# A change to a kernel

A Trainium2 kernel in Tile. Each change is traced through the code before it is run; then its result is given, and at the end why.

## The inputs

From the reference program:

~~~python
kernel_name = 'mk_prb_d2_jaxref_r4_6b225a'
~~~

The reference program's inputs, by name, type and shape:

~~~text
L0_attn_x: float32 [2, 2048, 256]
L0_attn_c_attn_w: float32 [256, 768]
L0_attn_c_attn_b: float32 [768]
L0_attn_c_proj_w: float32 [256, 256]
L0_attn_c_proj_b: float32 [256]
L0_ffn_ln_g: float32 [256]
L0_ffn_ln_b: float32 [256]
L0_ffn_abel_w: float32 [256, 256]
L0_ffn_abel_b: float32 [256]
L0_ffn_gate_w_moe: float32 [256, 8]
L0_ffn_gate_b_moe: float32 [8]
L0_ffn_w1: float32 [8, 256, 1024]
L0_ffn_b1: float32 [8, 1024]
L0_ffn_w2: float32 [8, 1024, 256]
L0_ffn_b2: float32 [8, 256]
L0_ffn_gens: float32 [3, 256, 256]
L0_ffn_mix_w: float32 [512, 1]
L0_ffn_mix_b: float32 [1]
L1_attn_in_proj_w: float32 [1024, 256]
L1_attn_conv_w: float32 [512, 1, 4]
L1_attn_conv_b: float32 [512]
L1_attn_x_proj_w: float32 [48, 512]
L1_attn_dt_proj_w: float32 [512, 16]
L1_attn_dt_proj_b: float32 [512]
L1_attn_A_log: float32 [512, 16]
L1_attn_D: float32 [512]
L1_attn_out_proj_w: float32 [256, 512]
L1_ffn_weight: float32 [256, 256]
L1_ffn_alpha: float32 [1]
L1_ffn_bias: float32 [256]
~~~

## The kernel

This version passes the check below. Parts that the changes do not touch are left out, as marked.

~~~python
from contextlib import ExitStack
import numpy as np
import concourse.bass as bass
import concourse.tile as tile
from concourse import mybir
from concourse.masks import make_identity
from concourse._compat import with_exitstack
F32 = mybir.dt.float32
AF = mybir.ActivationFunctionType
ALU = mybir.AluOpType
AX = mybir.AxisListType
PSUM = bass.MemoryType.PSUM
DRAM = bass.MemoryType.DRAM
P = 128
B = 2
S = 2048
D = 256
NT = B * S // P
TPB = S // P
CH = 512
H = 16
HS = 16
NG = 4
E = 8
# ... lines 25 to 27 left out
NB = DI // P
# ... lines 29 to 32 left out
BIG = 3.0e38
TERMS = 15
THETA = 2.0
SQUARINGS = 18
# ... lines 37 to 39 left out
def _place(table, sizes):
    at = 0
    for name, n in sizes:
        table[name] = (at, at + n)
        at += n
    return at
NCOLS = _place(
    _COLS,
    [
        ("bq", NG),
        ("bk", NG),
# ... lines 51 to 60 left out
NROWS = _place(
    _ROWS,
    [
        ("bv", D),
# ... lines 65 to 69 left out
        ("bias", D),
        ("abel_b", D),
        ("thr", SQUARINGS),
# ... lines 73 to 76 left out
def tile_model(ctx: ExitStack, tc: tile.TileContext, t, out):
    nc = tc.nc
    const = ctx.enter_context(tc.tile_pool(name="const", bufs=1))
# ... lines 80 to 83 left out
    def col(name):
        a, z = _COLS[name]
        return cols[:, a:z]
    def row(name):
        a, z = _ROWS[name]
        return rows[:, a:z]
    ident = const.tile([P, P], F32, name="ident")
    make_identity(nc, ident)
    ones = const.tile([P, P], F32, name="ones")
    nc.gpsimd.memset(ones, 1.0)
    xa = const.tile([P, NT, D], F32, name="xa")
    rot = const.tile([P, 2, D], F32, name="rot")
    def rstd_of(pool, mv, n, name):
        r = pool.tile([P, n], F32, tag="rstd", name=name)
        nc.vector.tensor_scalar(r, mv[:, :, 1], EPS, None, ALU.add)
        nc.scalar.activation(r, r, AF.Sqrt)
        nc.vector.reciprocal(r, r)
        return r
    def stats_of(pool, src, n, name):
        st = pool.tile([P, n, 6], F32, tag="st", name=f"st_{name}")
        mv = pool.tile([P, n, 2], F32, tag="mv", name=f"mv_{name}")
        for i in range(n):
            nc.vector.bn_stats(st[:, i, :], src[:, i, :])
            nc.vector.bn_aggr(mv[:, i, :], st[:, i, :])
        return mv
    def normalised(pool, src, mv, r, n, tag, name):
        y = pool.tile([P, n, D], F32, tag=tag, name=name)
        for i in range(n):
            nc.vector.tensor_scalar(
                y[:, i, :], src[:, i, :], mv[:, i, 0:1], r[:, i : i + 1], ALU.subtract, ALU.mult
            )
        return y
    x_tiles = t["x"].rearrange("(n p) d -> p n d", p=P)
# ... lines 117 to 124 stand in the diff
                name="pa_ps", bufs=4, space=PSUM
            ) as pa_ps:
                for c in range(NCH):
                    xg = xa[:, c * QT : (c + 1) * QT, :]
                    nc.sync.dma_start(xg, x_tiles[:, c * QT : (c + 1) * QT, :])
                for c in range(NCH):
                    xg = xa[:, c * QT : (c + 1) * QT, :]
                    mv = stats_of(pa, xg, QT, f"a{c}")
                    r = rstd_of(pa, mv, QT, f"ra{c}")
                    n1 = normalised(pa, xg, mv, r, QT, "n1", f"n1_{c}")
                    mv2 = stats_of(pa, n1, QT, f"b{c}")
                    r2 = rstd_of(pa, mv2, QT, f"rb{c}")
                    n2 = normalised(pa, n1, mv2, r2, QT, "n2", f"n2_{c}")
                    for k in range(2):
                        p1 = pa_ps.tile([P, CH], F32, tag="tr", name=f"p1_{c}_{k}")
                        p2 = pa_ps.tile([P, CH], F32, tag="tr", name=f"p2_{c}_{k}")
                        for i in range(QT):
                            ds = slice(k * P, (k + 1) * P)
                            nc.tensor.transpose(p1[:, i * P : (i + 1) * P], n1[:, i, ds], ident)
# ... lines 144 to 163 stand in the diff
    eye = pool.tile([P, 2, D], F32, tag="eye", bufs=1, name="eye")
    nc.gpsimd.memset(eye, 0.0)
    for k in range(2):
        nc.gpsimd.tensor_copy(eye[:, k, k * P : (k + 1) * P], ident)
    def product(lt, r, name):
        ps = ps_pool.tile([P, 2, D], F32, tag="misc", name=name)
        for m in range(2):
            for k in range(2):
                nc.tensor.matmul(
                    ps[:, m, :],
                    lhsT=lt[:, k, m * P : (m + 1) * P],
                    rhs=r[:, k, :],
                    start=(k == 0),
                    stop=(k == 1),
                )
        return ps
    def transposed(r, tag, bufs, name):
        ps = ps_pool.tile([P, 2, D], F32, tag="misc", name=f"{name}_ps")
        for m in range(2):
            for k in range(2):
                nc.tensor.transpose(
                    ps[:, k, m * P : (m + 1) * P], r[:, m, k * P : (k + 1) * P], ident
                )
        rt = pool.tile([P, 2, D], F32, tag=tag, bufs=bufs, name=name)
        nc.scalar.copy(rt, ps)
        return rt
    left = None
    for g in range(3):
        a = pool.tile([P, 2, D], F32, tag="ga", bufs=1, name=f"ga{g}")
        nc.sync.dma_start(a, t["gens"][g])
        at = pool.tile([P, 2, D], F32, tag="gat", bufs=1, name=f"gat{g}")
        nc.sync.dma_start(at, t["gens_t"][g])
        ab = pool.tile([P, 2, D], F32, tag="r", bufs=2, name=f"ab{g}")
        nc.scalar.activation(ab, a, AF.Abs)
        ps = ps_pool.tile([P, 2, D], F32, tag="misc", name=f"nrm{g}")
        for k in range(2):
            nc.tensor.matmul(ps[:, 0, :], lhsT=ones, rhs=ab[:, k, :], start=(k == 0), stop=(k == 1))
        norm = pool.tile([P, 1], F32, tag="norm", bufs=1, name=f"norm{g}")
        nc.vector.tensor_reduce(norm, ps[:, 0, :], AX.X, ALU.max)
        yield
        on = pool.tile([P, SQUARINGS], F32, tag="on", bufs=1, name=f"on{g}")
        nc.vector.tensor_scalar(on, row("thr"), norm, None, ALU.is_lt)
        off = pool.tile([P, SQUARINGS], F32, tag="off", bufs=1, name=f"off{g}")
        nc.vector.tensor_scalar(off, on, -0.5, 1.0, ALU.mult, ALU.add)
        down = pool.tile([P, SQUARINGS], F32, tag="down", bufs=1, name=f"down{g}")
        nc.vector.tensor_tensor_scan(down, off, off, 1.0, ALU.mult, ALU.bypass)
        scale = down[:, SQUARINGS - 1 : SQUARINGS]
        nc.vector.tensor_scalar(off, on, -1.0, 1.0, ALU.mult, ALU.add)
        fine = pool.tile([P, 2], F32, tag="fine", bufs=1, name=f"fine{g}")
        nc.vector.tensor_scalar(fine[:, 0:1], norm, NAN_NORM, None, ALU.is_lt)
        nc.vector.reciprocal(fine[:, 1:2], fine[:, 0:1])
        nc.vector.tensor_tensor(fine[:, 0:1], fine[:, 0:1], fine[:, 1:2], ALU.mult)
        nc.vector.tensor_tensor(on[:, 0:1], on[:, 0:1], fine[:, 0:1], ALU.mult)
        nc.vector.tensor_tensor(off[:, 0:1], off[:, 0:1], fine[:, 0:1], ALU.mult)
        yield
        nc.vector.tensor_scalar(at, at, scale, None, ALU.mult)
        nc.vector.tensor_scalar(a, a, scale, 1.0 / TERMS, ALU.mult, ALU.mult)
        r = pool.tile([P, 2, D], F32, tag="r", bufs=2, name=f"r{g}")
        nc.vector.tensor_tensor(r, a, eye, ALU.add)
        yield
        for k in range(TERMS - 1, 0, -1):
            ps = product(at, r, f"h{g}_{k}")
            r = pool.tile([P, 2, D], F32, tag="r", bufs=2, name=f"r{g}_{k}")
            nc.vector.scalar_tensor_tensor(r, ps, 1.0 / k, eye, ALU.mult, ALU.add)
            yield
        rt = transposed(r, "rt", 1, f"rt{g}")
        yield
        for i in range(SQUARINGS):
            j = SQUARINGS - 1 - i
            ps = product(rt, r, f"q{g}_{i}")
            keep = pool.tile([P, 2, D], F32, tag="ga", bufs=1, name=f"keep{g}_{i}")
            nc.scalar.activation(keep, r, AF.Copy, scale=off[:, j : j + 1])
            r = pool.tile([P, 2, D], F32, tag="r", bufs=2, name=f"r{g}_q{i}")
            nc.vector.scalar_tensor_tensor(r, ps, on[:, j : j + 1], keep, ALU.mult, ALU.add)
            yield
            if i < SQUARINGS - 1:
                rt = transposed(r, "rt", 1, f"rt{g}_{i}")
                yield
        if g == 0:
            left = transposed(r, "left", 1, "left0")
        elif g == 1:
            ps = product(r, left, "left1_ps")
            left = pool.tile([P, 2, D], F32, tag="left", bufs=1, name="left1")
            nc.scalar.copy(left, ps)
        else:
            ps = product(left, r, "rot_ps")
            nc.scalar.copy(rot, ps)
        yield
def attention(tc, t, col, row, ident, ones, xn1T, xa, rot):
# ... lines 253 to 454 stand in the diff
    QT = CH // P
    with ExitStack() as ctx:
        mp = ctx.enter_context(tc.tile_pool(name="mo", bufs=1))
        moeT = mp.tile([P, 2, B * S], F32, name="moeT")
        aw = mp.tile([P, 2, D], F32, name="aw")
        nc.sync.dma_start(aw, t["abel_w"])
        with ExitStack() as c1:
            gp = c1.enter_context(tc.tile_pool(name="mo_g", bufs=1))
            wp = c1.enter_context(tc.tile_pool(name="mo_w", bufs=2))
            hp = c1.enter_context(tc.tile_pool(name="mo_h", bufs=2))
            ps_h = c1.enter_context(tc.tile_pool(name="mo_ph", bufs=3, space=PSUM))
            ps_o = c1.enter_context(tc.tile_pool(name="mo_po", bufs=3, space=PSUM))
            ps_m = c1.enter_context(tc.tile_pool(name="mo_pm", bufs=2, space=PSUM))
            gw = gp.tile([P, 2, E], F32, name="gw")
            nc.sync.dma_start(gw, t["gate_w"])
            b2 = gp.tile([E, D], F32, name="b2")
            nc.sync.dma_start(b2, t["b2"])
            ps = ps_m.tile([P, NT, E], F32, tag="misc", name="lg_ps")
            for n in range(NT):
                for k in range(2):
                    nc.tensor.matmul(
                        ps[:, n, :],
                        lhsT=xn2T[:, k, n * P : (n + 1) * P],
                        rhs=gw[:, k, :],
                        start=(k == 0),
                        stop=(k == 1),
                    )
            full = [P, NT, E]
            lg = gp.tile(full, F32, name="lg")
            nc.vector.tensor_tensor(lg, ps, row("gate_b").unsqueeze(1).to_broadcast(full), ALU.add)
            iota = row("iota").unsqueeze(1).to_broadcast(full)
            late = gp.tile([P, E], F32, name="late")
            nc.vector.tensor_scalar(late, row("iota"), float(E), None, ALU.add)
            late = late.unsqueeze(1).to_broadcast(full)
            tmp = gp.tile(full, F32, name="tmp")
            best, picks = [], []
            for i in range(2):
                m = gp.tile([P, NT], F32, name=f"best{i}")
                nc.vector.tensor_reduce(m, lg, AX.X, ALU.max)
                nc.vector.tensor_tensor(
                    tmp, lg, m.unsqueeze(2).to_broadcast(full), ALU.is_equal
                )
                nc.vector.tensor_scalar(tmp, tmp, -float(E), None, ALU.mult)
                nc.vector.tensor_tensor(tmp, tmp, late, ALU.add)
                at = gp.tile([P, NT], F32, name=f"at{i}")
                nc.vector.tensor_reduce(at, tmp, AX.X, ALU.min)
                pick = gp.tile(full, F32, name=f"pick{i}")
                nc.vector.tensor_tensor(
                    pick, iota, at.unsqueeze(2).to_broadcast(full), ALU.is_equal
                )
                best.append(m)
                picks.append(pick)
                if i == 0:
                    nc.vector.tensor_scalar(tmp, pick, -BIG, None, ALU.mult)
                    nc.vector.tensor_tensor(lg, lg, tmp, ALU.add)
            w2nd = gp.tile([P, NT], F32, name="w2nd")
            nc.vector.tensor_tensor(w2nd, best[1], best[0], ALU.subtract)
            nc.scalar.activation(w2nd, w2nd, AF.Exp)
            w1st = gp.tile([P, NT], F32, name="w1st")
            nc.vector.tensor_scalar(w1st, w2nd, 1.0, None, ALU.add)
            nc.vector.reciprocal(w1st, w1st)
            nc.vector.tensor_tensor(w2nd, w2nd, w1st, ALU.mult)
            for pick, wt in zip(picks, (w1st, w2nd)):
                nc.vector.tensor_tensor(pick, pick, wt.unsqueeze(2).to_broadcast(full), ALU.mult)
            nc.vector.tensor_tensor(lg, picks[0], picks[1], ALU.add)
            wT = gp.tile([E, B * S], F32, name="wT")
            for c in range(NCH):
                ps = ps_m.tile([E, CH], F32, tag="misc", name=f"wT_{c}")
                for i in range(QT):
                    nc.tensor.transpose(ps[:, i * P : (i + 1) * P], lg[:, c * QT + i, :], ident)
# ... lines 525 to 527 left out
            nc.gpsimd.affine_select(
                out=one,
                in_=one,
                pattern=[[-1, E], [0, P]],
                compare_op=ALU.not_equal,
                fill=1.0,
                base=0,
                channel_multiplier=1,
            )
            for e in range(E):
# ... lines 538 to 541 left out
                for c in range(NCH):
                    cs = slice(c * CH, (c + 1) * CH)
                    hT = hp.tile([P, NF, CH], F32, tag="hT", name=f"hT_{e}_{c}")
                    for f in range(NF):
                        ph = ps_h.tile([P, CH], F32, tag="h", name=f"h_{e}_{c}_{f}")
                        for k in range(2):
                            nc.tensor.matmul(
                                ph,
                                lhsT=w1[:, k, f * P : (f + 1) * P],
                                rhs=xn2T[:, k, cs],
# ... lines 552 to 554 left out
                        nc.scalar.activation(
                            hT[:, f, :], ph, AF.Gelu, bias=col("b1")[:, e * NF + f : e * NF + f + 1]
                        )
                    pw = ps_m.tile([P, CH], F32, tag="misc", name=f"w_{e}_{c}")
                    nc.tensor.matmul(pw, lhsT=one[:, e, :], rhs=wT[:, cs], start=True, stop=True)
                    wb = hp.tile([P, CH], F32, tag="wb", name=f"wb_{e}_{c}")
                    nc.scalar.copy(wb, pw)
                    for d in range(2):
                        po = ps_o.tile([P, CH], F32, tag="o", name=f"o_{e}_{c}_{d}")
                        for f in range(NF):
                            nc.tensor.matmul(
                                po,
# ... lines 567 to 572 left out
                        nc.vector.tensor_tensor(ow, po, wb, ALU.mult)
                        if e == 0:
                            pb = ps_m.tile([P, CH], F32, tag="misc", name=f"b2_{c}_{d}")
                            nc.tensor.matmul(
                                pb, lhsT=b2[:, d * P : (d + 1) * P], rhs=wT[:, cs], start=True, stop=True
                            )
                            nc.vector.tensor_tensor(moeT[:, d, cs], ow, pb, ALU.add)
                        else:
                            nc.vector.tensor_tensor(moeT[:, d, cs], moeT[:, d, cs], ow, ALU.add)
        with ExitStack() as c2:
            fp = c2.enter_context(tc.tile_pool(name="mo_f", bufs=2))
            ps_f = c2.enter_context(tc.tile_pool(name="mo_pf", bufs=6, space=PSUM))
            W = 4
            for n0 in range(0, NT, W):
                both = fp.tile([P, W, 2, D], F32, tag="both", name=f"both_{n0}")
                for c in range(W // 2):
                    pa = ps_f.tile([P, 2, D], F32, tag="f", name=f"pa_{n0}_{c}")
                    pn = ps_f.tile([P, 2, D], F32, tag="f", name=f"pn_{n0}_{c}")
                    for i in range(2):
                        at = (n0 + 2 * c + i) * P
                        for k in range(2):
                            nc.tensor.matmul(
                                pa[:, i, :],
                                lhsT=xn2T[:, k, at : at + P],
# ... lines 597 to 600 left out
                        nc.tensor.matmul(
                            pa[:, i, :], lhsT=ones[0:1, :], rhs=row("abel_b")[0:1, :], start=False, stop=True
                        )
                        for k in range(2):
                            nc.tensor.matmul(
                                pn[:, i, :],
                                lhsT=moeT[:, k, at : at + P],
                                rhs=rot[:, k, :],
# ... lines 609 to 611 left out
                    nc.scalar.activation(both[:, 2 * c : 2 * c + 2, 0, :], pa, AF.Gelu)
                    nc.vector.tensor_copy(both[:, 2 * c : 2 * c + 2, 1, :], pn)
                mixed = fp.tile([P, W, 2 * D], F32, tag="mixed", name=f"mixed_{n0}")
                nc.vector.tensor_tensor(
                    mixed,
                    both.rearrange("p w s d -> p w (s d)"),
                    row("mix_w").unsqueeze(1).to_broadcast([P, W, 2 * D]),
                    ALU.mult,
                )
                g = fp.tile([P, W], F32, tag="g", name=f"g_{n0}")
                nc.vector.tensor_reduce(g, mixed, AX.X, ALU.add)
                nc.scalar.activation(g, g, AF.Sigmoid, bias=row("mix_b"))
                diff = fp.tile([P, W, D], F32, tag="diff", name=f"diff_{n0}")
                nc.gpsimd.tensor_tensor(diff, both[:, :, 1, :], both[:, :, 0, :], ALU.subtract)
                nc.vector.tensor_tensor(diff, diff, g.unsqueeze(2).to_broadcast([P, W, D]), ALU.mult)
                nc.gpsimd.tensor_tensor(diff, diff, both[:, :, 0, :], ALU.add)
                nc.vector.tensor_tensor(xa[:, n0 : n0 + W, :], xa[:, n0 : n0 + W, :], diff, ALU.add)
def state_space(tc, t, col, row, ident, ones, xa, out_tiles, stats_of, rstd_of):
    nc = tc.nc
    NC = S // CH
    QT = CH // P
    NPER = 2
    with ExitStack() as ctx:
        w = ctx.enter_context(tc.tile_pool(name="ss_w", bufs=1))
        one = ctx.enter_context(tc.tile_pool(name="ss_1", bufs=1))
        two = ctx.enter_context(tc.tile_pool(name="ss_2", bufs=2))
        bcp = ctx.enter_context(tc.tile_pool(name="ss_bc", bufs=2))
        wk = ctx.enter_context(tc.tile_pool(name="ss_k", bufs=5))
        dr = ctx.enter_context(tc.tile_pool(name="ss_d", bufs=2, space=DRAM))
        ps_y = ctx.enter_context(tc.tile_pool(name="ss_py", bufs=1, space=PSUM))
        ps_m = ctx.enter_context(tc.tile_pool(name="ss_pm", bufs=4, space=PSUM))
# ... lines 643 to 651 left out
        nc.scalar.activation(a_neg, col("a_log"), AF.Exp)
        nc.vector.tensor_scalar(a_neg, a_neg, -1.0, None, ALU.mult)
        wt = w.tile([P, 2, D], F32, name="wt")
        nc.sync.dma_start(wt, t["weight"])
        tern = w.tile([P, 2, D], F32, name="tern")
        nc.scalar.activation(tern, wt, AF.Abs)
        part = w.tile([P, 1], F32, name="part")
        nc.vector.tensor_reduce(part, tern, AX.XY, ALU.add)
        ps = ps_m.tile([P, 1], F32, tag="mm", name="absum")
        nc.tensor.matmul(ps, lhsT=ones, rhs=part, start=True, stop=True)
        lim = w.tile([P, 2], F32, name="lim")
        nc.vector.tensor_scalar(lim[:, 0:1], ps, 1.0 / (D * D), 0.7, ALU.mult, ALU.mult)
        nc.vector.tensor_scalar(lim[:, 1:2], lim[:, 0:1], -1.0, None, ALU.mult)
        nc.vector.tensor_scalar(tern, wt, lim[:, 0:1], None, ALU.is_gt)
        nc.vector.tensor_scalar(wt, wt, lim[:, 1:2], None, ALU.is_lt)
        nc.vector.tensor_tensor(tern, tern, wt, ALU.subtract)
        nc.vector.tensor_scalar(tern, tern, row("alpha"), None, ALU.mult)
        mvs, rs = [], []
        for c in range(NT // QT):
            mv = w.tile([P, QT, 2], F32, name=f"mv3_{c}")
            st = one.tile([P, QT, 6], F32, tag="st", bufs=2, name=f"st3_{c}")
            xg = xa[:, c * QT : (c + 1) * QT, :]
            for i in range(QT):
                nc.vector.bn_stats(st[:, i, :], xg[:, i, :])
                nc.vector.bn_aggr(mv[:, i, :], st[:, i, :])
            r = w.tile([P, QT], F32, name=f"r3_{c}")
            nc.vector.tensor_scalar(r, mv[:, :, 1], EPS, None, ALU.add)
            nc.scalar.activation(r, r, AF.Sqrt)
            nc.vector.reciprocal(r, r)
            mvs.append(mv)
            rs.append(r)
        carry, tail = [], []
        for b in range(B):
            cr = w.tile([P, DS, NB], F32, name=f"carry{b}")
            nc.gpsimd.memset(cr, 0.0)
            carry.append(cr)
            tl = w.tile([P, NB, DC - 1], F32, name=f"tail{b}")
            nc.gpsimd.memset(tl, 0.0)
            tail.append(tl)
        def work(name):
            return wk.tile([P, NB, CH], F32, tag="wk", name=name)
        for c in range(NC):
            for b in range(B):
                u = f"{b}_{c}"
                g = b * NC + c
                n0 = g * QT
                xg = xa[:, n0 : n0 + QT, :]
                n3 = one.tile([P, QT, D], F32, tag="n3", name=f"n3_{u}")
                for i in range(QT):
                    nc.vector.tensor_scalar(
# ... lines 702 to 706 left out
                        ALU.mult,
                    )
                nc.gpsimd.tensor_tensor(
                    xg, xg, row("bias").unsqueeze(1).to_broadcast([P, QT, D]), ALU.add
                )
                xnT = two.tile([P, 2, CH], F32, tag="xnT", name=f"xnT_{u}")
                for k in range(2):
                    ps = ps_m.tile([P, CH], F32, tag="mm", name=f"tr_{u}_{k}")
                    for i in range(QT):
                        nc.tensor.transpose(
                            ps[:, i * P : (i + 1) * P], n3[:, i, k * P : (k + 1) * P], ident
                        )
                    nc.scalar.copy(xnT[:, k, :], ps)
# ... lines 720 to 722 left out
                for m in range(2 * NB):
                    ps = ps_m.tile([P, CH], F32, tag="mm", name=f"in_{u}_{m}")
# ... lines 725 to 732 left out
                    if m < NB:
                        nc.scalar.copy(xr[:, m, DC - 1 :], ps)
# ... lines 735 to 737 left out
                for m in range(NB):
                    cw = col("conv_w")[:, m * DC : (m + 1) * DC]
                    nc.vector.tensor_scalar(
# ... lines 741 to 743 left out
                        col("conv_b")[:, m : m + 1],
                        ALU.mult,
                        ALU.add,
                    )
                    for k in range(1, DC):
                        nc.vector.scalar_tensor_tensor(
                            cv[:, m, :], xr[:, m, k : k + CH], cw[:, k : k + 1], cv[:, m, :], ALU.mult, ALU.add
# ... lines 751 to 754 left out
                ps = ps_m.tile([DR + 2 * DS, CH], F32, tag="mm", name=f"xp_{u}")
# ... lines 756 to 764 left out
                for m in range(NB):
                    ps = ps_m.tile([P, CH], F32, tag="mm", name=f"dt_{u}_{m}")
# ... lines 767 to 769 left out
                    nc.scalar.activation(
                        dt[:, m, :], ps, AF.Identity, bias=col("dt_b")[:, m : m + 1]
                    )
                s1, s2 = work(f"s1_{u}"), work(f"s2_{u}")
                nc.vector.scalar_tensor_tensor(s1, dt, -1.0, dt, ALU.mult, ALU.max)
                nc.scalar.activation(s1, s1, AF.Exp, scale=-1.0)
                nc.vector.tensor_scalar(s2, s1, 1.0, None, ALU.add)
# ... lines 777 to 779 left out
                nc.vector.scalar_tensor_tensor(dt, dt, 0.0, s2, ALU.max, ALU.add)
                dx = two.tile([P, NB, CH], F32, tag="dx", name=f"dx_{u}")
                nc.gpsimd.tensor_tensor(dx, dt, xs, ALU.mult)
                y = ps_y.tile([P, NB, CH], F32, tag="y", name=f"y_{u}")
                bc = None
                for n in range(DS):
# ... lines 786 to 794 left out
                    for m in range(NB):
                        nc.scalar.activation(
                            da[:, m, :], dt[:, m, :], AF.Exp, scale=a_neg[:, m * DS + n : m * DS + n + 1]
                        )
                    nc.vector.tensor_tensor(uh, dx, bc[:, 0, i : i + 1, :].to_broadcast(full), ALU.mult)
                    hh = work(f"hh_{u}_{n}")
                    for m in range(NB):
                        nc.vector.tensor_tensor_scan(
                            hh[:, m, :], da[:, m, :], uh[:, m, :], carry[b][:, n, m : m + 1], ALU.mult, ALU.add
                        )
                    nc.scalar.copy(carry[b][:, n, :], hh[:, :, CH - 1])
                    nc.gpsimd.tensor_tensor(hh, hh, bc[:, 1, i : i + 1, :].to_broadcast(full), ALU.mult)
                    for m in range(NB):
                        nc.tensor.matmul(
                            y[:, m, :], lhsT=ident, rhs=hh[:, m, :], start=(n == 0), stop=(n == DS - 1)
# ... lines 810 to 816 left out
                for h in range(2):
                    ps = ps_m.tile([P, 2, D], F32, tag="mm", name=f"out_{u}_{h}")
                    for i in range(2):
                        at = slice((2 * h + i) * P, (2 * h + i + 1) * P)
# ... lines 821 to 840 left out
def _layout(i):
# ... lines 842 to 844 left out
    qkv, qkv_b = f["L0_attn_c_attn_w"], f["L0_attn_c_attn_b"]
# ... lines 846 to 853 left out
    bk = spread(qkv_b[None, D : 2 * D]).reshape(NG, NG, 32)
# ... lines 855 to 909 left out
~~~

## The check

Each version is built for the chip and then run in the instruction-level simulator with its race detector on. The run must end, and the outputs must be finite and agree with the reference within bounds. A version can fail by a data race, a semaphore race, a deadlock, NaN or inf, wrong values, a read of memory that it has not written, or a refusal by the build. The simulator fills memory that was never written with NaN and refuses most reads of bytes that still belong to an earlier tile. Tile gives a tile its slot at its first write; tiles of one tag take their slots in the order in which the code first writes them, while other ready work may be reordered; a deadlock over slots is found when the kernel is built.

## Change 1, to the kernel above

~~~diff
--- before.py
+++ after.py
@@ -117,8 +117,8 @@
     out_tiles = out.rearrange("(n p) d -> p n d", p=P)
     QT = CH // P
     NCH = NT // QT
-    with tc.tile_pool(name="x2", bufs=1) as x2p:
-        xn2T = x2p.tile([P, 2, B * S], F32, name="xn2T")
+    with tc.tile_pool(name="x2", bufs=1, space=DRAM) as x2p:
+        xn2_d = x2p.tile([P, 2, B * S], F32, name="xn2_d")
         with tc.tile_pool(name="x1", bufs=1) as x1p:
             xn1T = x1p.tile([P, 2, B * S], F32, name="xn1T")
             with tc.tile_pool(name="pa", bufs=2) as pa, tc.tile_pool(
@@ -144,20 +144,27 @@
                             nc.tensor.transpose(p2[:, i * P : (i + 1) * P], n2[:, i, ds], ident)
                         cs = slice(c * CH, (c + 1) * CH)
                         nc.scalar.copy(xn1T[:, k, cs], p1)
+                        x2 = pa.tile([P, CH], F32, tag="x2", name=f"x2_{c}_{k}")
                         nc.vector.tensor_scalar(
-                            xn2T[:, k, cs],
+                            x2,
                             p2,
                             col("ln_g")[:, k : k + 1],
                             col("ln_b")[:, k : k + 1],
                             ALU.mult,
                             ALU.add,
                         )
+                        nc.sync.dma_start(xn2_d[:, k, cs], x2)
                     nc.gpsimd.tensor_tensor(xg, xg, n1, ALU.add)
                     nc.gpsimd.tensor_tensor(
                         xg, xg, row("b_proj").unsqueeze(1).to_broadcast([P, QT, D]), ALU.add
                     )
             attention(tc, t, col, row, ident, ones, xn1T, xa, rot)
-        experts(tc, t, col, row, ident, ones, xn2T, xa, rot)
+        with tc.tile_pool(name="x2s", bufs=1) as x2s:
+            xn2T = x2s.tile([P, 2, B * S], F32, name="xn2T")
+            for c in range(NCH):
+                cs = slice(c * CH, (c + 1) * CH)
+                nc.sync.dma_start(xn2T[:, :, cs], xn2_d[:, :, cs])
+            experts(tc, t, col, row, ident, ones, xn2T, xa, rot)
     state_space(tc, t, col, row, ident, ones, xa, out_tiles, stats_of, rstd_of)
 def exponentials(tc, t, row, ident, ones, pool, ps_pool, rot):
     nc = tc.nc
@@ -253,202 +260,292 @@
     nc = tc.nc
     NJ = S // CH
     QT = CH // P
+    HC = CH // 2
+    BF = mybir.dt.bfloat16
     with ExitStack() as ctx:
         w = ctx.enter_context(tc.tile_pool(name="at_w", bufs=1))
-        qkv = ctx.enter_context(tc.tile_pool(name="at_qkv", bufs=2))
+        qk = ctx.enter_context(tc.tile_pool(name="at_qk", bufs=3))
+        vp = ctx.enter_context(tc.tile_pool(name="at_v", bufs=2))
         pp = ctx.enter_context(tc.tile_pool(name="at_p", bufs=3))
         sm = ctx.enter_context(tc.tile_pool(name="at_s", bufs=2))
         ex = ctx.enter_context(tc.tile_pool(name="at_e", bufs=1))
-        ps_s = ctx.enter_context(tc.tile_pool(name="at_ps", bufs=2, space=PSUM))
-        ps_v = ctx.enter_context(tc.tile_pool(name="at_pv", bufs=2, space=PSUM))
-        ps_m = ctx.enter_context(tc.tile_pool(name="at_pm", bufs=2, space=PSUM))
+        ps_s = ctx.enter_context(tc.tile_pool(name="at_ps", bufs=3, space=PSUM))
+        ps_v = ctx.enter_context(tc.tile_pool(name="at_pv", bufs=1, space=PSUM))
+        ps_m = ctx.enter_context(tc.tile_pool(name="at_pm", bufs=1, space=PSUM))
         wq = w.tile([P, 2, NG, P], F32, name="wq")
         nc.sync.dma_start(wq, t["wq"])
         wk = w.tile([P, 2, NG, P], F32, name="wk")
         nc.sync.dma_start(wk, t["wk"])
         wv = w.tile([P, 2, D], F32, name="wv")
         nc.sync.dma_start(wv, t["wv"])
-        wo = w.tile([P, NG, D], F32, name="wo")
-        nc.sync.dma_start(wo, t["w_proj"])
-        mask = w.tile([P, P], F32, name="mask")
-        nc.gpsimd.memset(mask, 0.0)
-        nc.gpsimd.affine_select(
-            out=mask,
-            in_=mask,
-            pattern=[[-1, P]],
-            compare_op=ALU.is_ge,
-            fill=-BIG / 10,
-            base=0,
-            channel_multiplier=1,
-        )
-        sums = w.tile([P, NG, 32], F32, name="sums")
-        nc.gpsimd.memset(sums, 0.0)
-        nc.gpsimd.affine_select(
-            out=sums,
-            in_=sums,
-            pattern=[[-32, NG], [0, 32]],
-            compare_op=ALU.not_equal,
-            fill=1.0,
-            base=-HS,
-            channel_multiplier=1,
-        )
+        wo = w.tile([P, 2, D], F32, name="wo")
+        for g in range(NG):
+            for j in range(NG):
+                r0 = (g % 2) * NG * HS + j * HS
+                nc.scalar.dma_start(
+                    wo[r0 : r0 + HS, g // 2, :], t["w_proj"][32 * j : 32 * j + HS, g, :]
+                )
+        identb = w.tile([P, P], BF, name="identb")
+        nc.gpsimd.tensor_copy(identb, ident)
+        masks = []
+        for step, name in ((1, "mask_qk"), (-1, "mask_kq")):
+            mask = w.tile([P, P], BF, name=name)
+            nc.gpsimd.memset(mask, 0.0)
+            nc.gpsimd.affine_select(
+                out=mask,
+                in_=mask,
+                pattern=[[-step, P]],
+                compare_op=ALU.is_ge,
+                fill=-BIG / 10,
+                base=0,
+                channel_multiplier=step,
+            )
+            masks.append(mask)
         places = []
         for i in range(2):
             pl = w.tile([P, QT, NG, 32], F32, name=f"place{i}")
             nc.gpsimd.memset(pl, 0.0)
             places.append(pl)
-        background = exponentials(tc, t, row, ident, ones, ex, ps_m, rot)
-        n_steps = 3 * (4 + TERMS - 1 + 2 * SQUARINGS)
-        per_unit = -(-n_steps // (B * NG * NJ))
         def project(b, g):
-            qT = qkv.tile([P, S], F32, tag="qT", name=f"qT_{b}_{g}")
-            kT = qkv.tile([P, S], F32, tag="kT", name=f"kT_{b}_{g}")
-            v = qkv.tile([P, TPB, NG, 32], F32, tag="v", name=f"v_{b}_{g}")
+            u = f"{b}_{g}"
+            qT = qk.tile([P, S], F32, tag="qT", name=f"qT_{u}")
+            kT = qk.tile([P, S], F32, tag="kT", name=f"kT_{u}")
+            made = {"qT": qT, "kT": kT}
+            def steps():
+                for c in range(NJ // 2):
+                    for dst, wt, bias in ((qT, wq, "bq"), (kT, wk, "bk")):
+                        ps = ps_s.tile([P, 2, CH], F32, tag="sc", name=f"{bias}_{u}_{c}")
+                        for h in range(2):
+                            at = b * S + (2 * c + h) * CH
+                            for k in range(2):
+                                nc.tensor.matmul(
+                                    ps[:, h, :],
+                                    lhsT=wt[:, k, g, :],
+                                    rhs=xn1T[:, k, at : at + CH],
+                                    start=(k == 0),
+                                    stop=(k == 1),
+                                )
+                        nc.scalar.activation(
+                            dst[:, 2 * c * CH : (2 * c + 2) * CH],
+                            ps.rearrange("p h c -> p (h c)"),
+                            AF.Identity,
+                            bias=col(bias)[:, g : g + 1],
+                        )
+                        yield
+            return made, steps()
+        def project_v(b, g, made):
+            u = f"{b}_{g}"
+            v = made["v"] = vp.tile([P, TPB, NG, 32], F32, tag="v", name=f"v_{u}")
             nc.gpsimd.memset(v[:, :, :, HS:32], 1.0)
-            for c in range(NJ):
-                for dst, wt, bias in ((qT, wq, "bq"), (kT, wk, "bk")):
-                    ps = ps_m.tile([P, CH], F32, tag="misc", name=f"{bias}_{b}_{g}_{c}")
+            GW = NG * HS
+            ps = ps_s.tile([P, TPB, GW], F32, tag="sc", name=f"vps_{u}")
+            for i in range(TPB):
+                at = b * S + i * P
+                for k in range(2):
+                    nc.tensor.matmul(
+                        ps[:, i],
+                        lhsT=xn1T[:, k, at : at + P],
+                        rhs=wv[:, k, g * GW : (g + 1) * GW],
+                        start=(k == 0),
+                        stop=(k == 1),
+                    )
+            bv = row("bv")[:, g * GW : (g + 1) * GW].rearrange("p (j i) -> p j i", i=HS)
+            for j in range(NG):
+                nc.vector.tensor_tensor(
+                    v[:, :, j, 0:HS],
+                    ps[:, :, j * HS : (j + 1) * HS],
+                    bv[:, j : j + 1, :].to_broadcast([P, TPB, HS]),
+                    ALU.add,
+                )
+        def maxima(b, g, made):
+            qT, kT = made["qT"], made["kT"]
+            for j in range(NJ):
+                u = f"{b}_{g}_{j}"
+                best = sm.tile([P, QT, NG, NJ], F32, tag="best", name=f"best_{u}")
+                for i in range(QT):
+                    qs = slice(j * CH + i * P, j * CH + (i + 1) * P)
+                    for c in range(j + 1):
+                        n = CH if c < j else (i + 1) * P
+                        for pr in range(2):
+                            ps = ps_s.tile([P, 2, CH], F32, tag="sc", name=f"m_{u}_{i}_{c}_{pr}")
+                            for h in range(2):
+                                r0 = 32 * (2 * pr + h)
+                                nc.tensor.matmul(
+                                    ps[:, h, 0:n],
+                                    lhsT=qT[r0 : r0 + 32, qs],
+                                    rhs=kT[r0 : r0 + 32, c * CH : c * CH + n],
+                                    start=True,
+                                    stop=(c < j),
+                                )
+                            if c == j:
+                                for h in range(2):
+                                    nc.tensor.matmul(
+                                        ps[:, h, n - P : n],
+                                        lhsT=identb,
+                                        rhs=masks[0],
+                                        start=False,
+                                        stop=True,
+                                    )
+                            nc.vector.tensor_reduce(
+                                best[:, i, 2 * pr : 2 * pr + 2, c], ps[:, :, 0:n], AX.X, ALU.max
+                            )
+                            if (i, c, pr) == (QT - 1, j, 1):
+                                pl = places[j % 2]
+                                nc.vector.tensor_reduce(
+                                    pl[:, :, :, HS], best[:, :, :, 0 : j + 1], AX.X, ALU.max, negate=True
+                                )
+                                pt = ps_m.tile([P, CH], F32, tag="misc", name=f"mt_{u}")
+                                for q in range(QT):
+                                    nc.tensor.transpose(
+                                        pt[:, q * P : (q + 1) * P],
+                                        pl[:, q].rearrange("p j i -> p (j i)"),
+                                        ident,
+                                    )
+                                js = slice(j * CH, (j + 1) * CH)
+                                nc.vector.tensor_tensor(qT[:, js], qT[:, js], pt, ALU.add)
+                            yield
+        def attend(b, g, made, attn):
+            qT, kT, v = made["qT"], made["kT"], made["v"]
+            def values(j, kb, pr, off, pt, pv):
+                for h in range(2):
+                    for f in range(2):
+                        lo, hi = max(off, f * HC), (f + 1) * HC
+                        if lo < hi:
+                            r0 = 32 * (2 * h + f)
+                            nc.tensor.matmul(
+                                pv[r0 : r0 + 32, pr, lo - f * HC : HC],
+                                lhsT=v[:, kb, 2 * pr + h, :],
+                                rhs=pt[:, h, lo:hi],
+                                start=False,
+                                stop=(kb == (QT * j + 1 if f == 0 else QT * j + 3)),
+                                tile_position=(0, r0),
+                            )
+            def finish(j, pv):
+                u = f"{b}_{g}_{j}"
+                raw = sm.tile([P, 2, HC], F32, tag="raw", bufs=1, name=f"raw_{u}")
+                nc.scalar.copy(raw, pv)
+                tr = ps_m.tile([P, 2, 2, 2, 2, 32], F32, tag="misc", name=f"tr_{u}")
+                for pr in range(2):
                     for k in range(2):
-                        nc.tensor.matmul(
-                            ps,
-                            lhsT=wt[:, k, g, :],
-                            rhs=xn1T[:, k, b * S + c * CH : b * S + (c + 1) * CH],
-                            start=(k == 0),
-                            stop=(k == 1),
-                        )
-                    nc.scalar.activation(
-                        dst[:, c * CH : (c + 1) * CH],
-                        ps,
-                        AF.Identity,
-                        bias=col(bias)[:, g : g + 1],
-                    )
-            GW = NG * HS
-            bv = row("bv")[:, g * GW : (g + 1) * GW].rearrange("p (j i) -> p j i", i=HS)
-            for c in range(2):
-                n = TPB // 2
-                ps = ps_m.tile([P, n, NG, HS], F32, tag="misc", name=f"vps_{b}_{g}_{c}")
-                for i in range(n):
-                    at = b * S + (c * n + i) * P
-                    for k in range(2):
-                        nc.tensor.matmul(
-                            ps[:, i],
-                            lhsT=xn1T[:, k, at : at + P],
-                            rhs=wv[:, k, g * GW : (g + 1) * GW],
-                            start=(k == 0),
-                            stop=(k == 1),
-                        )
-                for j in range(NG):
-                    nc.vector.tensor_tensor(
-                        v[:, c * n : (c + 1) * n, j, 0:HS],
-                        ps[:, :, j, :],
-                        bv[:, j : j + 1, :].to_broadcast([P, n, HS]),
-                        ALU.add,
-                    )
-            return qT, kT, v
-        def maxima(b, g, j, qT, kT):
-            best = sm.tile([P, QT, NG, NJ], F32, tag="best", name=f"best_{b}_{g}_{j}")
-            for i in range(QT):
-                qs = slice(j * CH + i * P, j * CH + (i + 1) * P)
-                for c in range(j + 1):
-                    n = CH if c < j else (i + 1) * P
-                    for pr in range(2):
-                        ps = ps_s.tile([P, 2, CH], F32, tag="sc", name=f"m_{b}_{g}_{j}_{i}_{c}_{pr}")
+                        nc.tensor.transpose(
+                            tr[:, pr, k].rearrange("p h f i -> p (h f i)"),
+                            raw[:, pr, k * P : (k + 1) * P],
+                            ident,
+                        )
+                inv = sm.tile([P, 2, 2, 2, 2], F32, tag="inv", name=f"inv_{u}")
+                nc.vector.reciprocal(inv, tr[:, :, :, :, :, HS])
+                for pr in range(2):
+                    for f in range(2):
+                        n0 = 2 * f
+                        c0 = (g * NG + 2 * pr) * HS
+                        nc.vector.tensor_tensor(
+                            attn[j][:, n0 : n0 + 2, c0 : c0 + 2 * HS].rearrange("p k (h i) -> p k h i", i=HS),
+                            tr[:, pr, :, :, f, 0:HS],
+                            inv[:, pr, :, :, f].unsqueeze(3).to_broadcast([P, 2, 2, HS]),
+                            ALU.mult,
+                        )
+            late = None
+            for j in range(NJ):
+                if g == 0:
+                    attn[j] = vp.tile([P, QT, D], F32, tag="attn", bufs=5, name=f"attn_{b}_{j}")
+                pv = ps_v.tile([P, 2, HC], F32, tag="pv", name=f"pv_{b}_{g}_{j}")
+                nc.vector.memset(pv, 0.0)
+                for kb in range(QT * (j + 1)):
+                    off = max(0, kb - QT * j) * P
+                    for pr in (1, 0):
+                        ps = ps_s.tile([P, 2, CH], F32, tag="sc", name=f"s_{b}_{g}_{j}_{kb}_{pr}")
+                        pt = pp.tile([P, 2, CH], F32, tag="pt", name=f"p_{b}_{g}_{j}_{kb}_{pr}")
                         for h in range(2):
                             r0 = 32 * (2 * pr + h)
                             nc.tensor.matmul(
-                                ps[:, h, 0:n],
-                                lhsT=qT[r0 : r0 + 32, qs],
-                                rhs=kT[r0 : r0 + 32, c * CH : c * CH + n],
+                                ps[:, h, off:CH],
+                                lhsT=kT[r0 : r0 + 32, kb * P : (kb + 1) * P],
+                                rhs=qT[r0 : r0 + 32, j * CH + off : (j + 1) * CH],
                                 start=True,
-                                stop=True,
+                                stop=(kb < QT * j),
                             )
-                        if c == j:
-                            dg = ps[:, :, n - P : n]
-                            nc.vector.tensor_tensor(
-                                dg, dg, mask.unsqueeze(1).to_broadcast([P, 2, P]), ALU.add
-                            )
-                        nc.vector.tensor_reduce(
-                            best[:, i, 2 * pr : 2 * pr + 2, c], ps[:, :, 0:n], AX.X, ALU.max
-                        )
-            pl = places[j % 2]
-            nc.vector.tensor_reduce(
-                pl[:, :, :, HS], best[:, :, :, 0 : j + 1], AX.X, ALU.max, negate=True
-            )
-            ps = ps_m.tile([P, CH], F32, tag="misc", name=f"mt_{b}_{g}_{j}")
-            for i in range(QT):
-                nc.tensor.transpose(
-                    ps[:, i * P : (i + 1) * P], pl[:, i].rearrange("p j i -> p (j i)"), ident
-                )
-            qs = slice(j * CH, (j + 1) * CH)
-            nc.vector.tensor_tensor(qT[:, qs], qT[:, qs], ps, ALU.add)
-        def attend(b, g, j, qT, kT, v):
-            pv = ps_v.tile([P, CH], F32, tag="pv", name=f"pv_{b}_{g}_{j}")
-            last = QT * (j + 1) - 1
-            for kb in range(last + 1):
-                off = max(0, kb - QT * j) * P
-                for pr in range(2):
-                    ps = ps_s.tile([P, 2, CH], F32, tag="sc", name=f"s_{b}_{g}_{j}_{kb}_{pr}")
-                    pt = pp.tile([P, 2, CH], F32, tag="pt", name=f"p_{b}_{g}_{j}_{kb}_{pr}")
-                    for h in range(2):
-                        r0 = 32 * (2 * pr + h)
-                        nc.tensor.matmul(
-                            ps[:, h, off:CH],
-                            lhsT=kT[r0 : r0 + 32, kb * P : (kb + 1) * P],
-                            rhs=qT[r0 : r0 + 32, j * CH + off : (j + 1) * CH],
-                            start=True,
-                            stop=True,
-                        )
-                    nc.scalar.activation(
-                        pt[:, :, off:CH], ps[:, :, off:CH], AF.Exp, scale=float(HS) ** -0.5
+                        if kb >= QT * j:
+                            for h in range(2):
+                                nc.tensor.matmul(
+                                    ps[:, h, off : off + P],
+                                    lhsT=identb,
+                                    rhs=masks[1],
+                                    start=False,
+                                    stop=True,
+                                )
+                        nc.scalar.activation(
+                            pt[:, :, off:CH], ps[:, :, off:CH], AF.Exp, scale=float(HS) ** -0.5
+                        )
+                        if late is not None:
+                            late()
+                        late = lambda a=(j, kb, pr, off, pt, pv): values(*a)
+                        yield
+                late()
+                late = None
+                finish(j, pv)
+                if g == NG - 1:
+                    done.append(output(b, j, attn[j]))
+        def output(b, j, attn):
+            aT = sm.tile([P, 2, CH], F32, tag="aT", bufs=1, name=f"aT_{b}_{j}")
+            for k in range(2):
+                ps = ps_m.tile([P, CH], F32, tag="misc", name=f"aTp_{b}_{j}_{k}")
+                for i in range(QT):
+                    nc.tensor.transpose(
+                        ps[:, i * P : (i + 1) * P], attn[:, i, k * P : (k + 1) * P], ident
                     )
-                    if kb >= QT * j:
-                        dg = pt[:, :, off : off + P]
-                        nc.gpsimd.affine_select(
-                            out=dg,
-                            in_=dg,
-                            pattern=[[0, 2], [1, P]],
-                            compare_op=ALU.is_ge,
-                            fill=0.0,
-                            base=0,
-                            channel_multiplier=-1,
-                        )
-                    for h in range(2):
-                        hj = 2 * pr + h
-                        nc.tensor.matmul(
-                            pv[32 * hj : 32 * hj + 32, off:CH],
-                            lhsT=v[:, kb, hj, :],
-                            rhs=pt[:, h, off:CH],
-                            start=(kb == 0),
-                            stop=(kb == last),
-                        )
-            raw = sm.tile([P, CH], F32, tag="raw", name=f"raw_{b}_{g}_{j}")
-            nc.vector.tensor_copy(raw, pv)
-            den = ps_m.tile([P, CH], F32, tag="misc", name=f"den_{b}_{g}_{j}")
-            nc.tensor.matmul(
-                den, lhsT=sums.rearrange("p j i -> p (j i)"), rhs=raw, start=True, stop=True
-            )
-            inv = sm.tile([P, CH], F32, tag="inv", name=f"inv_{b}_{g}_{j}")
-            nc.vector.reciprocal(inv, den)
-            nc.vector.tensor_tensor(raw, raw, inv, ALU.mult)
+                nc.scalar.copy(aT[:, k, :], ps)
+                yield
             for c in range(2):
-                po = ps_m.tile([P, 2, D], F32, tag="misc", name=f"po_{b}_{g}_{j}_{c}")
+                po = ps_m.tile([P, 2, D], F32, tag="misc", name=f"po_{b}_{j}_{c}")
                 for i in range(2):
                     at = (2 * c + i) * P
-                    nc.tensor.matmul(
-                        po[:, i, :], lhsT=raw[:, at : at + P], rhs=wo[:, g, :], start=True, stop=True
-                    )
+                    for k in range(2):
+                        nc.tensor.matmul(
+                            po[:, i, :],
+                            lhsT=aT[:, k, at : at + P],
+                            rhs=wo[:, k, :],
+                            start=(k == 0),
+                            stop=(k == 1),
+                        )
                 n0 = b * TPB + j * QT + 2 * c
                 nc.vector.tensor_tensor(xa[:, n0 : n0 + 2, :], xa[:, n0 : n0 + 2, :], po, ALU.add)
-        for b in range(B):
-            for g in range(NG):
-                qT, kT, v = project(b, g)
-                for j in range(NJ):
-                    maxima(b, g, j, qT, kT)
-                    attend(b, g, j, qT, kT, v)
-                    for _ in range(per_unit):
-                        next(background, None)
-        for _ in background:
+                yield
+        groups = [(b, g) for b in range(B) for g in range(NG)]
+        rotate = exponentials(tc, t, row, ident, ones, ex, ps_m, rot)
+        n_units = 2 * QT * NJ * (NJ + 1) // 2
+        rot_every = len(groups) * n_units // (3 * (5 + TERMS - 1 + 2 * SQUARINGS))
+        made, attn, done = {}, {}, []
+        made[0], steps = project(*groups[0])
+        for _ in steps:
             pass
+        tick = 0
+        for s in range(len(groups) + 1):
+            ahead, first, second = iter(()), iter(()), iter(())
+            if s + 1 < len(groups):
+                made[s + 1], ahead = project(*groups[s + 1])
+            if s < len(groups):
+                first = maxima(*groups[s], made[s])
+            if s > 0:
+                second = attend(*groups[s - 1], made[s - 1], attn)
+            if s < len(groups):
+                project_v(*groups[s], made[s])
+            for i in range(n_units):
+                next(first, None)
+                next(second, None)
+                if i % (n_units // 6) == n_units // 12:
+                    next(ahead, None)
+                tick += 1
+                if tick % rot_every == 0:
+                    next(rotate, None)
+                elif done and tick % 3 == 0:
+                    if next(done[0], done) is done:
+                        done.pop(0)
+            for x in (first, second, ahead):
+                for _ in x:
+                    pass
+        for x in (*done, rotate):
+            for _ in x:
+                pass
 def experts(tc, t, col, row, ident, ones, xn2T, xa, rot):
     nc = tc.nc
     NCH = B * S // CH
~~~

### Trace

1. The hunks in order.
 - `xn2T` moves to the DRAM tile `xn2_d`, is staged through `x2` (tag "x2", 2 KiB, pool `pa`), and is reloaded in 8 chunks before `experts`.
 - Attention pools: `at_qk` 3, `at_v` 2, `at_p` 3. PSUM: "sc" 3 x 2 banks, "pv" 1, "misc" 1.
 - Weights: `wo` repacked to [P,2,D], bf16 `identb`, two bf16 masks, `sums` removed.
 - `project`, `maxima`, `attend` and `output` become generators; `project_v` is a plain function.
 - `pv` becomes [P,2,256], with memset 0 and `start=False` matmuls. `finish` normalises into `attn[j]` (tag "attn", bufs=5).
 - A driver interleaves the generators through `tick`, `rot_every` and `done`.

2. DRAM round trip. `nc.sync.dma_start(xn2_d[:, k, cs], x2)` runs for c = 0..7 and k = 0,1, which covers [P,2,4096]. The reload `xn2T[:, :, cs]` reads both k of each c. Every byte has a writer under that name, and since `xn2_d` is a tile, its dependencies are tracked. Closed.

3. PSUM count. "sc" is [P,2,512] fp32 = 4 KiB = 2 banks, so three slots take 6. `pv` is 2x256x4 = 2 KiB, one bank. "misc" takes one. The total is 8. `vps` is [P,16,64] = 4 KiB and each 64-column slice stays inside one bank. Closed.

4. SBUF bytes per partition during attention.
 - const: 32768 (`xa`) + 2048 + 1024, plus rows and cols, partly left out. The visible users suggest about 6.3 KiB plus 0.6 KiB, near 6.9 KB in all. That gives about 42.8 KB.
 - `xn1T` 32768.
 - at_w: 4096+4096+2048+2048+256+512+4096 = 17152.
 - at_qk 49152; at_v 16384+20480 = 36864; at_p 12288.
 - at_s: 512+2048+128+4096 = 6784.
 - at_e: 14336 plus about 352.
 
 The sum is near 212.5 thousand, against about 208 KiB (the Trainium skill's SBUF page). It is tight, but the printed lines show no excess. The row and column tables are left out, so no refusal can be claimed.

5. Does `pv` accumulate properly with no `start=True`? `nc.vector.memset(pv, 0.0)` precedes it. The Trainium skill's PSUM page says that on trn2 a zero memset with no `first_mm` gives the same answer whether a bit is set or clear. Each j gets its own memset. For f=0 the last kb is 4j+1, since at off=256 `lo < hi` fails; for f=1 it is 4j+3. The stop flags match. Closed.

6. Masks. The `mask_qk` matmul adds `identb.T @ mask`, so row p is a query and column c a key, and c > p is filled. For `mask_kq`, channel_multiplier is -1 and the pattern step is +1, so it keeps query >= key. Both matmul operands are bf16 and the output is fp32 PSUM. The fill -3e37 fits bf16, and Exp of it gives 0. Closed.

7. Single-slot tags. Is a "misc" tile held across a yield? `mt` is filled and consumed before its yield. `tr` is consumed within `finish`. `output` copies `ps` before yielding, and each step of `exponentials` consumes its product before yielding. "sc" is likewise consumed inside each step. `pt` has 3 slots, and `late` reads it one step later. `pv` is freed by `nc.scalar.copy(raw, pv)` before the next j's memset. In code order these all close.

8. qT/kT with 3 slots. At step s, group s+1 is being projected, s is in `maxima` and s-1 in `attend`: three live. The tile for s+1 is first written at i = 6 of step s, and group s-2 was drained at the end of step s-1. `v` holds s and s-1 in 2 slots. Closed.

9. Lifetime of `attn`, five slots. Tiles for b=0, j=0..3 are first written at s=1 (g=0), which takes 4 slots. Their last readers are the transposes in `output(0, j, ...)`, appended to `done` when g = 3, at s=4. For b=1, g=0 (s=5), `finish(0)` writes a fifth tile and `finish(1)` a sixth. The sixth needs tile (0,0) released. Are the steps of `output(0,0)` issued before that?

10. The driver constants. `n_units = 2 * QT * NJ * (NJ + 1) // 2` = 2*4*4*5//2 = 80. `len(groups)` = 8. `rot_every = 8*80 // (3 * (5 + 15 - 1 + 36))` = 640 // 165 = 3. The driver reads:
 `if tick % rot_every == 0: next(rotate, None)`
 `elif done and tick % 3 == 0:`
 With `rot_every` = 3, every tick divisible by 3 takes the first branch, so the `elif` is false at ticks 3, 6, ..., 720. The exhaustion of `rotate` does not change this, because `next(rotate, None)` still occupies the branch. No `output` generator advances inside the loop.

11. Is there another drain? The inner `for x in (first, second, ahead)` leaves `done` out. Only `for x in (*done, rotate)` after all nine values of s runs them. Calling `output(...)` creates a generator and emits nothing. So the first reader of tile (0,0) by `output` is issued after every write for b=1.

12. Can the scheduler rescue that by reordering? `finish` at (1,0,1) writes "misc" tile `tr`, whose reader is the `tensor_tensor` that first writes `attn[1]` of b=1. That write wants a sixth slot while (0,0) to (0,3) and (1,0) hold five. `tr` therefore keeps the only "misc" slot. `output(0,0)` must write its own "misc" tile `aTp_0_0_0` before `attn` (0,0) can be released. "misc" tiles are first written in code order, and this one comes after `tr`. The attn write waits for the release, the release waits for the `aTp` transposes, and these wait for `tr`. It is a cycle on every schedule.

13. Remaining places. `tile_position=(0, r0)` matches output partitions r0 = 0/32/64/96, with lhsT of 128 rows. The 16-row `wo` pieces start at 0, 16, ..., 112 and cover both halves, matching head order in `attn`. `inv` reads column HS, where v holds ones. No other fault is visible.

14. Weighing. The space total is tight and partly left out, so it is only possible. The slot cycle on "attn" is certain from printed constants and is found while the kernel is built, before any value or race could matter. The forecast is a build that stops on a slot deadlock.

Verdict before the run: it deadlocks (chance of passing: 4 in 100).

### Result

The version deadlocked.

~~~text
DeadlockException: Deadlock detected!
Tile attn_1_1_7650 (needed by I-7949, InstTensorTensor from kernel.py::441) is waiting for a slot of tag 'attn' of pool 'at_v' (bufs=5); all of that tag's slots are held by attn_0_0_1460, attn_0_1_1641, attn_0_2_1942, attn_0_3_2378, attn_1_0_7471.
Tile rt2_7_ps_7974 (needed by I-7975, InstMatmult from kernel.py::191) is waiting for a slot of tag 'misc' of pool 'at_pm' (bufs=1); all of that tag's slots are held by tr_1_0_1_7942.
Tile pv_1_1_0_8983 (needed by I-8984, InstMemset from kernel.py::452) is waiting for a slot of tag 'pv' of pool 'at_pv' (bufs=1); all of that tag's slots are held by pv_1_0_3_8390.
Tile raw_1_0_3_8922 (needed by I-8923, InstTensorCopy from kernel.py::426) is waiting for a slot of tag 'raw' of pool 'at_s' (bufs=1); all of that tag's slots are held by raw_1_0_2_8376.
Tile v_1_3_10243 (needed by I-10244, InstMemset from kernel.py::339) is waiting for a slot of tag 'v' of pool 'at_v' (bufs=2); all of that tag's slots are held by v_1_1_7425, v_1_2_8937.
Tile p_1_1_0_1_0_9042 (needed by I-9047, InstActivation from kernel.py::476) is waiting for a slot of tag 'pt' of pool 'at_p' (bufs=3); all of that tag's slots are held by p_1_1_0_0_0_8999, p_1_1_0_0_1_8986, p_1_1_0_1_1_9016.
Tile m_1_2_0_3_0_0_9090 (needed by I-9091, InstMatmult from kernel.py::373) is waiting for a slot of tag 'sc' of pool 'at_ps' (bufs=3); all of that tag's slots are held by s_1_1_0_1_0_9041, s_1_1_0_2_0_9075, s_1_1_0_2_1_9058.
If the tiles on a line above must be live at the same time, raise bufs= for their tag or give some of them another tag.
  line 1003, in kernel: with tile.TileContext(nc) as tc:
~~~

## Trying a fix

Steps 9 to 12 found this. `attn_1_1_7650` is the sixth tile for `bufs=5`; `tr_1_0_1_7942` holds "misc" for I-7949's operands. The `elif` hides `done` behind `rot_every` = 3. A repair can issue the `output` steps before that write; making the branch independent does so without more space.

~~~diff
--- before.py
+++ after.py
@@ -538,5 +538,5 @@
                 if tick % rot_every == 0:
                     next(rotate, None)
-                elif done and tick % 3 == 0:
+                if done and tick % 3 == 0:
                     if next(done[0], done) is done:
                         done.pop(0)
~~~

`output(0, 0)` is queued at tick 329, and its transposes follow at ticks 330 and 333. `output(0, 3)`, queued at 400, issues its transposes at 402 and 405, before tick 409 first writes a b = 1 tile. All "misc" tiles are consumed before their yields, so code order closes. No bytes are added. The remaining risk is the tight SBUF total of step 4, or a value fault that the deadlock hid. Chance of passing: 80 in 100.

The patched version stopped with an error in the simulator.

~~~text
RuntimeError: I-1492: start=False matmul into pv_0_0_0_1461 outside an open accumulation group in that PSUM bank (none started, already stopped, or the data belongs to another group): missing start=True?
~~~

### A second try, on top of the first

The first fault is gone: the build ends, and a fault that it hid now shows. I-1492 is a `start=False` matmul into `pv_0_0_0_1461`. `nc.vector.memset(pv, 0.0)` opens no accumulation group, and every matmul in `values` has `start=False`. Zero data alone, as step 5 weighed it, does not satisfy the check. Each quadrant r0 holds both `pr` halves of one bank, so a second `start=True` there would clear the first half's bits, and a stop at `pr` 1 precedes the write at `pr` 0. A repair can use one opener per quadrant covering all 512 columns, and one stop at its last write, at `pr` 0. The block `ident[0:32, 32:64]` is zero, so a matmul with it writes zeros and needs no new SBUF tile.

~~~diff
--- before.py
+++ after.py
@@ -418,5 +418,5 @@
                                 rhs=pt[:, h, lo:hi],
                                 start=False,
-                                stop=(kb == (QT * j + 1 if f == 0 else QT * j + 3)),
+                                stop=(pr == 0 and kb == (QT * j + 1 if f == 0 else QT * j + 3)),
                                 tile_position=(0, r0),
                             )
@@ -450,5 +450,13 @@
                     attn[j] = vp.tile([P, QT, D], F32, tag="attn", bufs=5, name=f"attn_{b}_{j}")
                 pv = ps_v.tile([P, 2, HC], F32, tag="pv", name=f"pv_{b}_{g}_{j}")
-                nc.vector.memset(pv, 0.0)
+                for q in range(NG):
+                    nc.tensor.matmul(
+                        pv[32 * q : 32 * q + 32].rearrange("p r c -> p (r c)"),
+                        lhsT=ident[0:32, 32:64],
+                        rhs=xn1T[0:32, 0, 0:CH],
+                        start=True,
+                        stop=False,
+                        tile_position=(0, 32 * q),
+                    )
                 for kb in range(QT * (j + 1)):
                     off = max(0, kb - QT * j) * P
~~~

Each quadrant gets one start over its whole bank row, then only adds, and one stop after both halves are done. The last writes are kb = 4j+1 for f = 0 and 4j+3 for f = 1, with `pr` 0 issued after `pr` 1. No space is added. The risks are how the check treats a stop that names only some columns, the 32-row opener before 128-row matmuls in one bank, and later value faults. Chance of passing: 70 in 100.

The patched version passed the check.

The run confirms both repairs together: the `output` steps now release the `attn` tiles in time, and the per-quadrant openers and late stops satisfy the group check. The first patch cures the deadlock; the second gives the same sums as the zeroed `pv` would on trn2, so it only quiets the check. The single stop was not tested apart from the opener. The change's `memset` gives way to four TensorE matmuls per `pv`, whose 32-row tiles precede 128-row writes in one bank in queue order only. The patched version was not run on a chip.

## Why change 1 failed

Tiles of one tag take slots in code order, and a slot frees only after its tile's last accessor; this comes from the Tile rules and the message. Before the change `attend` issued the projection matmuls itself, so no reader was deferred.

The second rule comes from the simulator's message: a `start=False` matmul that is under the group check, as here, needs an open accumulation group in its PSUM bank, and a `memset` opens none. Before the change `start=(kb == 0)` opened one for each head. By the Trainium skill's PSUM page the zeroed data would give right sums on trn2, so at this second fault only the check objects.

On a chip. The build stops while the instructions are being ordered, so no program exists and nothing reaches a chip.

The trace in hindsight. Steps 10 to 12 decided the first fault. The "misc" waiter in the message, `rt2_7_ps`, stands ahead of step 12's `aTp_0_0_0` in code order, and the cycle is the same. Step 5 closed the `start=False` matmuls on their values alone, but the check also wants an open group, so its "Closed" did not hold for the check, and the "No other fault is visible" of step 13 missed the same fault. Step 4 rested on an estimate of left-out tables; the patched version adds no SBUF tile and builds, so the space doubt is settled.

To carry over. When deferred generators hold the last readers of a fixed-slot tag, compute the driver's derived constants and check that the steps with those readers are issued before the write that needs one slot more than the tag's `bufs`. For accumulation, check which matmul opens the group and which closes it, besides what the sum would be.
